# A change to a kernel

A Trainium2 kernel in raw Bass. Each change is traced through the code before it is run; then its result is given, and at the end why.

## The inputs

From the reference program:

~~~python
kernel_name = 'mk_decoder_preln_d4_seqx_r8_aa96a4'
~~~

The reference program's inputs, by name, type and shape:

~~~text
x: float32 [32, 64, 128]
ctx_1024: float32 [32, 64, 128]
L0_attn_Wq: float32 [128, 128]
L0_attn_bq: float32 [128]
L0_attn_Wk: float32 [128, 128]
L0_attn_bk: float32 [128]
L0_attn_Wv: float32 [128, 128]
L0_attn_bv: float32 [128]
L0_attn_rel_bias: float32 [31, 16]
L0_attn_Wo: float32 [128, 128]
L0_attn_bo: float32 [128]
L0_xattn_wqg: float32 [128]
L0_xattn_bqg: float32 [128]
L0_xattn_wkg: float32 [128]
L0_xattn_bkg: float32 [128]
L0_xattn_wvg: float32 [128]
L0_xattn_bvg: float32 [128]
L0_xattn_wql: float32 [128]
L0_xattn_bql: float32 [128]
L0_xattn_wkl: float32 [128]
L0_xattn_bkl: float32 [128]
L0_xattn_wvl: float32 [128]
L0_xattn_bvl: float32 [128]
L0_xattn_wp: float32 [128]
L0_xattn_bp: float32 [128]
L0_ffn_Wr: float32 [128, 8]
L0_ffn_W1: float32 [8, 128, 512]
L0_ffn_b1: float32 [8, 512]
L0_ffn_W2: float32 [8, 512, 128]
L0_ffn_b2: float32 [8, 128]
L1_attn_W_qkv: float32 [128, 3072]
L1_attn_W_o1: float32 [1024, 128]
L1_attn_W_o2: float32 [128, 128]
L1_attn_gamma: float32 [128]
L1_xattn_W_q: float32 [128, 128]
L1_xattn_W_k: float32 [128, 128]
L1_xattn_W_v: float32 [128, 128]
L1_xattn_W_o: float32 [128, 128]
L1_ffn_gate_weight: float32 [8, 128]
L1_ffn_ln_gamma: float32 [128]
L1_ffn_ln_beta: float32 [128]
L1_ffn_wi: float32 [8, 128, 512]
L1_ffn_wo: float32 [8, 512, 128]
L1_ffn_conf_w1: float32 [64, 128]
L1_ffn_conf_b1: float32 [64]
L1_ffn_conf_w2: float32 [1, 64]
L1_ffn_conf_b2: float32 [1]
L1_ffn_comp_w: float32 [1, 128]
L1_ffn_comp_b: float32 [1]
L2_attn_W_DQ: float32 [64, 8]
L2_attn_W_UQ: float32 [8, 64]
L2_attn_W_DKV: float32 [128, 8]
L2_attn_W_UKV: float32 [16, 128]
L2_attn_W_QR: float32 [64, 8]
L2_attn_W_KR: float32 [64, 8]
L2_attn_W_O: float32 [8, 8]
L2_attn_q_norm_w: float32 [8]
L2_attn_k_norm_w: float32 [8]
L2_xattn_igate_kernel: float32 [384, 4]
L2_xattn_igate_bias: float32 [4]
L2_xattn_fgate_kernel: float32 [384, 4]
L2_xattn_fgate_bias: float32 [4]
L2_xattn_outnorm_scale: float32 [128]
L2_ffn_rms_weight: float32 [128]
L2_ffn_gate_w: float32 [8, 128]
L2_ffn_w1: float32 [8, 448, 128]
L2_ffn_w2: float32 [8, 128, 448]
L2_ffn_w3: float32 [8, 448, 128]
L3_attn_Wq: float32 [128, 128]
L3_attn_Wk: float32 [128, 128]
L3_attn_Wv: float32 [128, 128]
L3_attn_Wo: float32 [128, 128]
L3_attn_bo: float32 [128]
L3_attn_rel_emb: float32 [17]
L3_xattn_Wq: float32 [128, 128]
L3_xattn_bq: float32 [128]
L3_xattn_Wk: float32 [128, 128]
L3_xattn_bk: float32 [128]
L3_xattn_Wv: float32 [128, 128]
L3_xattn_bv: float32 [128]
L3_xattn_Wo: float32 [128, 128]
L3_xattn_bo: float32 [128]
L3_ffn_n1_w: float32 [128]
L3_ffn_qkv_w: float32 [384, 128]
L3_ffn_o_w: float32 [128, 128]
L3_ffn_n2_w: float32 [128]
L3_ffn_gate_w: float32 [8, 128]
L3_ffn_up_w: float32 [512, 128]
L3_ffn_down_w: float32 [128, 512]
~~~

## The kernel

This version passes the check below. Parts that the changes do not touch are left out, as marked.

~~~python
from collections import namedtuple
from contextlib import ExitStack
import numpy as np
import concourse.bass as bass
from concourse import mybir
F32 = mybir.dt.float32
ALU = mybir.AluOpType
ACT = mybir.ActivationFunctionType
AX = mybir.AxisListType
P = 128
D = 128
B, S = 32, 64
NT = 8
HT = 4
GROUP = NT * P
NG = B * S // GROUP
HEADS, HD = 16, 8
E = 8
# ... lines 19 to 22 left out
INNER, WH = 1024, 64
# ... lines 24 to 67 left out
def lay_out(i):
# ... lines 69 to 72 left out
    def attention(name, wq, wk, wv, wo):
        small[name + "_wq"], small[name + "_wk"] = wq, wk
        small[name + "_wv"], small[name + "_wo"] = pair_columns(wv), wo
# ... lines 76 to 132 left out
    turned = w[:, :2 * INNER].reshape(D, 2 * HEADS, 2, 32)[:, :, ::-1].reshape(D, 2 * INNER)
# ... lines 134 to 148 left out
def signals(core, names):
    words = names.split()
    turns = core.turns
    first = turns.taken
    turns.taken += len(words)
    return namedtuple("Signals", words)(*core.halves[turns.half][first:turns.taken])
class Turns:
    half, taken = 1, 0
class Core:
    def __init__(self, nc, ctx, where, big):
        self.nc, self.ctx, self.where = nc, ctx, where
        self.halves = [[ctx.enter_context(nc.semaphore(f"signal_{h}_{i}")) for i in range(SIGNALS)]
# ... lines 161 to 163 left out
        self.big = {"L1_qkv": self.buf("L1_qkv", big["L1_qkv"])}
        layers = [[n for n in big if n[:3] == layer] for layer in ("L0f", "L1f", "L2f")]
        place = self.buf("experts_weights", [P, max(sum(big[n][1] for n in layer) for layer in layers)])
        for layer in layers:
            at = 0
            for n in layer:
# ... lines 170 to 175 stand in the diff
        self.hn = self.buf("hn", [P, NT, D])
        self.hT = self.buf("hT", [P, GROUP])
        self.ctx_tok = self.buf("ctx_tok", [P, NT, D])
        self.ctxT = self.buf("ctxT", [P, GROUP])
        self.q_apart = self.buf("q_apart", [P, NT, 2, 2, S])
# ... lines 181 to 190 stand in the diff
        self.decay3 = self.buf("decay3", [P, S])
        self.vx = self.buf("vx", [P, NT, 2, HEADS // 2, 2 * (HD + 1)])
        self.minus_half = self.buf("minus_half", [P, 2 * HEADS])
        self.q_of_h = self.buf("q_of_h", [P, 3 * D])
        self.v_of_h = self.buf("v_of_h", [P, D])
        self.counts = self.buf("counts", [P, E])
        self.tiny = self.buf("tiny", [P, NT, 16, E])
# ... lines 198 to 203 left out
        self.turns.half, self.turns.taken = 1 - self.turns.half, 0
# ... lines 205 to 207 left out
    def buf(self, name, shape):
        return self.ctx.enter_context(self.nc.sbuf_tensor(name, shape, F32))
    def w(self, name):
        at, n, rows = self.where[name]
        return self.small[0:rows, at:at + n]
    def room(self, k, n=1):
        return self.arena[:, k * 1024:(k + n) * 1024]
class SomeTiles(Core):
    def __init__(self, c, first, end):
        own, columns = slice(first, end), slice(first * P, end * P)
        self.nt, self.own_tiles = end - first, own
# ... lines 219 to 221 left out
        self.bias0, self.decay3, self.minus_half, self.counts = c.bias0, c.decay3, c.minus_half, c.counts
        self.scaled_bias, self.row_open, self.count_open = c.scaled_bias, c.row_open, c.count_open
# ... lines 224 to 231 stand in the diff
    ap = ap.unsqueeze(dim)
    shape = list(ap.shape)
    shape[dim] = n
    return ap.to_broadcast(shape)
def tok(t):
    return slice(t * P, (t + 1) * P)
# ... lines 238 to 241 left out
NORM = "stats moments square var_eps rstd scaled weighted ready "
def norm_vector(c, v, s, src, dst, kind="mean", weight=None, shift=None):
# ... lines 244 to 250 left out
    for t in range(c.nt):
# ... lines 252 to 257 left out
        if weight is not None:
            v.wait_ge(s.scaled, t + 1)
            v.tensor_tensor(dst[:, t], dst[:, t], weight, ALU.mult)\
                .then_inc(s.ready if shift is None else s.weighted, 1)
        if shift is not None:
            v.wait_ge(s.weighted, t + 1)
            v.tensor_tensor(dst[:, t], dst[:, t], shift, ALU.add).then_inc(s.ready, 1)
def norm_gpsimd(c, g, s, eps, kind="mean"):
    mean, var = c.moments[:, :, 0], c.moments[:, :, 1]
    g.wait_ge(s.moments, c.nt)
    if kind == "rms":
        g.tensor_tensor(c.rstd[:], mean, mean, ALU.mult).then_inc(s.square, 1)
        g.wait_ge(s.square, 1)
        g.tensor_tensor(c.rstd[:], c.rstd[:], var, ALU.add).then_inc(s.square, 1)
        g.wait_ge(s.square, 2)
        var = c.rstd[:]
# ... lines 274 to 283 stand in the diff
def turn_scalar(c, act, s, dst, half=0):
    for t in range(4 * half, 4 * half + 4):
        act.wait_ge(s.turned_ps, t + 1)
        act.copy(dst[:, tok(t)], c.ps[:, t % 4, 0:P]).then_inc(s.turned, 1)
def attention(c, n, keys_from="h", mode="plain", q_scale=1.0, exp_scale=1.0, bias=False,
# ... lines 289 to 299 stand in the diff
    if mode == "sparse":
        sp = signals(c, "row_starts top less_max summed candidates tau compared row_open open_ps count_open step "
                     "shifted_tau less_tau")
    kvT = c.hT if keys_from == "h" else c.ctxT
# ... lines 304 to 310 stand in the diff
    of_tiles = lambda half, k: c.tiny[:, 4 * half:4 * half + 4, 4 * k:4 * k + 4].rearrange("p t a b -> p t (a b)")
    sums, rms_of = (lambda t: of_tiles(t // 4, 0)[:, t % 4]), (lambda t: of_tiles(t // 4, 1)[:, t % 4])
    squares = lambda t: c.room(5)[:, (t % 4) * 256:(t % 4 + 1) * 256]
    scores_ps = lambda t: c.ps[:, 2 * (t % 2):2 * (t % 2) + 2].rearrange("p m n -> p (m n)")
    q_ps = lambda t: c.ps[:, 4 + t % 4, 0:P]
    k_ps = lambda t: c.ps[:, 4 + t % 4, P:2 * P]
    maps_ps = lambda t: c.ps[:, 4 + t % 4, 0:3 * D]
    maps = lambda t: c.room(3 + t % 4 // 2)[:, (t % 2) * 512:(t % 2) * 512 + 3 * D]
    o_ps = lambda t: c.ps[:, 6 + t % 2, 0:144]
    oT_ps = lambda t: c.ps[:, 6 + t % 2, 256:256 + P]
    y_ps = lambda t: c.ps[:, 6 + t % 2, 384:384 + P]
# ... lines 322 to 324 left out
    with nc.Block() as block:
        if loads:
            @block.sync
            def _(sp):
                for m in ("L1f_w1", "L1f_w2"):
                    sp.wait_ge(c.loaded[m], 16)
                for m in loads:
                    sp.dma_start(c.big[m][:], c.dram[m]).then_inc(c.loaded[m], 16)
        @block.tensor
# ... lines 334 to 340 stand in the diff
                    if t >= 4:
                        pe.wait_ge(s.qk_read, t - 3)
                    if mode == "latent":
# ... lines 344 to 429 left out
        def _(act):
# ... lines 431 to 443 left out
            def take_queries_and_keys(t):
                act.wait_ge(s.k_ps, t + 1)
                halves_of = lambda a: a.rearrange("p (m k) -> p m k", m=2)
                if bias:
                    if t == 0:
                        act.wait_ge(s.bias_scaled, 1)
                    for m in range(2):
                        for b in range(2):
                            last = act.activation(c.q_apart[part(b), t, m, b], q_ps(t)[part(b), part(m)],
                                                  ACT.Identity, bias=c.scaled_bias[part(b), m:m + 1],
                                                  scale=q_scale)
                    last.then_inc(s.q_ready, 1)
                    for m in range(2):
                        last = act.activation(kc[:, t, m], k_ps(t)[:, part(m)], ACT.Identity,
                                              bias=c.w(n + "_bk")[:, m:m + 1])
                    last.then_inc(s.qk_read, 1)
                    return
                for b in range(2):
                    own = c.q_apart[part(b), t, :, b]
                    if mode == "latent":
                        last = act.activation(own, halves_of(q_ps(t)[part(b)]), ACT.Identity,
                                              scale=c.w("L2a_qn")[part(b)])
# ... lines 466 to 487 left out
            def weights(k):
# ... lines 489 to 492 left out
                act.activation(buf(k), buf(k), ACT.Relu if mode == "sparse" else ACT.Exp,
                               scale=exp_scale).then_inc(s.probs_ready, 1)
            for k in range(nt + 3):
# ... lines 496 to 513 left out
                if k < nt and mode != "sparse":
                    weights(k)
        @block.gpsimd
        def _(g):
            c.begin(g)
# ... lines 519 to 525 stand in the diff
                row_starts = c.room(6)[:, 0:nt * HEADS * TOP]
                g.memset(row_starts, 1.0).then_inc(sp.row_starts, 1)
# ... lines 528 to 545 stand in the diff
                for t in tiles:
                    v.wait_ge(l.squared, t + 1)
                    v.tensor_reduce(sums(t), heads(squares(t)), AX.X, ALU.add).then_inc(l.sums, 1)
                mean, inv, work = (of_tiles(half, k) for k in range(3))
                v.wait_ge(l.sums, 4 * half + 4)
                v.tensor_scalar(mean, mean, 1.0 / HD, 1.1920929e-07, ALU.mult, ALU.add).then_inc(l.means, 1)
# ... lines 552 to 554 left out
                v.tensor_tensor(work, mean, inv, ALU.mult).then_inc(l.step, 1)
# ... lines 556 to 573 left out
            def shift(t):
# ... lines 575 to 588 left out
                src = ps
                if mode != "plain":
                    src = shaped
# ... lines 592 to 602 left out
            def add(t):
                x = c.h if rms else c.x
                v.wait_ge(s.y_ps, t + 1)
                v.tensor_tensor(x[:, t], x[:, t], y_ps(t), ALU.add).then_inc(s.y_added, 1)
                if out_bias:
                    v.wait_ge(s.y_added, t + 1)
                    v.tensor_tensor(x[:, t], x[:, t], c.w(n + "_bo"), ALU.add).then_inc(s.biased, 1)
            def less_threshold(t):
                shaped = buf(t).rearrange("p (h k) -> p h k", k=S)
                v.tensor_tensor(shaped, shaped, bcast(c.row_inv[:, t], 2, S), ALU.subtract)\
# ... lines 613 to 619 stand in the diff
                    else:
                        shift(k)
                if 0 <= k - 2 < nt:
# ... lines 623 to 635 stand in the diff
            last = v.max(out=top[:, HEADS * t + h], in_=z(t)[:, h * S:(h + 1) * S])
        last.then_inc(sp.top, 1)
    v.wait_ge(sp.top, c.nt)
    v.tensor_copy(of_head, top[:, :, 0]).then_inc(s.max_ready, 1)
    v.wait_ge(s.max_ready, 1)
    v.tensor_tensor(top, top, bcast(of_head, 2, TOP), ALU.subtract).then_inc(sp.less_max, 1)
# ... lines 642 to 668 left out
def sort_rows(c, v, step, t, z):
# ... lines 670 to 672 left out
    src, at = spare[1], 0
# ... lines 674 to 676 left out
    while k <= S:
        j = k // 2
        while j >= 1:
            dst = spare[at % 2]
# ... lines 681 to 690 left out
            src = dst
            j //= 2
        k *= 2
    sums = spare[at % 2]
    v.tensor_tensor_scan(sums, c.room(1), src, 0.0, ALU.mult, ALU.add).then_inc(step, 1)
    v.wait_ge(step, done + at + 1)
    v.scalar_tensor_tensor(out=shaped(src), in0=shaped(sums), scalar=-1.0,
# ... lines 698 to 700 left out
    v.tensor_reduce(c.row_inv[:, t], shaped(src), AX.X, ALU.max).then_inc(step, 1)
    v.wait_ge(step, done + at + 3)
# ... lines 703 to 711 stand in the diff
    vT = [c.room(2)[:, i * 512:(i + 1) * 512] for i in range(2)]
    score = c.room(3)[:, 0:512].rearrange("p (b m e) -> p b m e", b=2, e=32)
    score_ps = c.ps[:, 0:2, 0:256].rearrange("p b (m e) -> p b m e", e=32)
    row = c.tiny[:, 0].rearrange("p a b -> p (a b)")
# ... lines 716 to 719 left out
    with nc.Block() as block:
        @block.tensor
        def _(pe):
            pe.wait_ge(s.q_ready, 2)
# ... lines 724 to 748 left out
            last.then_inc(s.y_ps, 1)
        @block.scalar
        def _(act):
            for i, n in enumerate(SETS):
                act.activation(vT[i], c.ctxT[:], ACT.Identity, bias=c.w("L0x_bv" + n),
                               scale=c.w("L0x_wv" + n)).then_inc(s.v_ready, 1)
            act.wait_ge(s.shifted, 1)
            act.activation(score, score, ACT.Exp, scale=D ** -0.5).then_inc(s.exp_ready, 1)
            for m in range(4):
                act.wait_ge(s.turned_ps, m + 1)
                act.copy(blocks_of[:, m * 512:(m + 1) * 512], c.ps[:, 2 + m]).then_inc(s.turned, 1)
# ... lines 760 to 775 stand in the diff
                v.wait_ge(s.q_scaled, i + 1)
                v.tensor_tensor(q[i], q[i], bcast(c.w("L0x_bq" + n), 1, HT), ALU.add).then_inc(s.q_ready, 1)
            v.wait_ge(s.scores_ps, 1)
            v.tensor_reduce(stat(0), score_ps, AX.X, ALU.max).then_inc(s.max_ready, 1)
            v.wait_ge(s.max_ready, 1)
            v.tensor_tensor(score, score_ps, bcast(stat(0), 3, 32), ALU.subtract).then_inc(s.shifted, 1)
            v.wait_ge(s.exp_ready, 1)
# ... lines 783 to 793 left out
            v.wait_ge(s.y_ps, 1)
            y = c.att[:]
            v.scalar_tensor_tensor(out=y, in0=c.ps[:, 6].rearrange("p (t d) -> p t d", t=HT), scalar=2.0,
                                   in1=bcast(c.w("L0x_wp"), 1, HT), op0=ALU.mult, op1=ALU.mult)\
                .then_inc(s.doubled, 1)
            v.wait_ge(s.doubled, 1)
# ... lines 800 to 805 stand in the diff
    v.wait_ge(s.logits_ps, NT)
    v.tensor_copy(T[:, :, 0], c.ps[:, bank, 0:NT * E].rearrange("p (t e) -> p t e", t=NT))\
# ... lines 808 to 816 left out
def experts(c, n, top, gated):
# ... lines 818 to 827 stand in the diff
    tiles_of = lambda i: range(HT * (i // E), HT * (i // E) + HT)
    hidden = lambda i: c.room(2 * (i % 2), 2)[0:width].rearrange("p (c n) -> p c n", c=chunks)
    act_buf = lambda k: c.room(4)[0:width, (k % 2) * 512:(k % 2 + 1) * 512]
    T = c.tiny
    wT = c.room(5)[0:E]
    ps_small = 7
    with nc.Block() as block:
# ... lines 835 to 841 stand in the diff
                          c.w(n + ("_wr" if n == "L0f" else "_gate")), start=True, stop=True)\
                    .then_inc(s.logits_ps, 1)
            def up(i):
                tokens = c.hT[:, 512 * (i // E):512 * (i // E) + 512]
                for j in range(chunks):
# ... lines 847 to 849 left out
                    if gated:
                        for w, bank, sig in (("w1", 0, s.up_ps), ("w3", 2, s.gate_ps)):
                            if k >= 2:
                                pe.wait_ge(s.hidden_ready, k - 1)
# ... lines 854 to 900 left out
        def _(act):
            for half in range(2):
                turn_scalar(c, act, s, c.hT, half)
            def activate(i):
                for j in range(chunks):
# ... lines 906 to 911 left out
                    else:
# ... lines 913 to 919 left out
                        else:
                            act.activation(out, c.ps[:, k % 4], ACT.Gelu).then_inc(s.hidden_ready, 1)
# ... lines 922 to 925 left out
            if n == "L0f":
                for half in range(2):
                    act.wait_ge(s.wT_ps, 4 * half + 4)
                    act.copy(wT[:, half * 512:(half + 1) * 512], c.ps[0:E, 6 - half]).then_inc(s.wT_ready, 1)
            for i in range(1, PASSES):
                activate(i)
# ... lines 932 to 945 stand in the diff
                    norm_vector(c, v, r, c.h, c.hn, "mean", c.w(n + "_gamma"), c.w(n + "_beta"))
                v.tensor_tensor(c.x[:], c.x[:], c.h[:], ALU.add).then_inc(s.base, 1)
            route_vector(c, v, s, top, ps_small)
# ... lines 949 to 1006 left out
            if n == "L0f":
                v.wait_ge(s.rank_ps, NT)
                for t in range(NT):
                    v.tensor_tensor(c.x[:, t], c.x[:, t], c.ps[:, 7 - t // 4, tok(t % 4)], ALU.add)\
                        .then_inc(s.base, 1)
            if gated:
                hide(0)
            for i in range(PASSES):
                if gated and i + 1 < PASSES:
                    hide(i + 1)
                v.wait_ge(s.down_ps, i + 1)
                for q, t in enumerate(tiles_of(i)):
                    if i % E == 0:
                        v.wait_ge(s.base, t + 1 if n == "L0f" else 1)
                    else:
                        v.wait_ge(s.added, HT * (i - 1) + q + 1)
# ... lines 1023 to 1036 stand in the diff
    sines = lambda k: c.room((2, 8)[k])
    values = lambda t: c.room((3, 7)[t % 2])
# ... lines 1039 to 1041 left out
    with nc.Block() as block:
        @block.sync
        def _(sp):
            for m in ("L0f_w1", "L0f_w2"):
                sp.wait_ge(c.loaded[m], 16)
            for m in ("L1f_w1", "L1f_w2"):
                sp.dma_start(c.big[m][:], c.dram[m]).then_inc(c.loaded[m], 16)
# ... lines 1049 to 1055 stand in the diff
                if t > 0 or k > 0:
                    pe.wait_ge(s.by_sin, 2 * t + k)
                if t > 0:
                    pe.wait_ge(s.scored, t)
# ... lines 1060 to 1064 left out
                last.then_inc(s.plain_ps, 1)
# ... lines 1066 to 1131 left out
        def _(act):
            for half in range(NT // 4):
                turn_scalar(c, act, s, c.hT, half)
            for k in range(NT + 1):
# ... lines 1136 to 1146 left out
                for j in range(2):
                    act.wait_ge(s.probsT_ps, 2 * t + j + 1)
                    if t > 0:
                        act.wait_ge(s.o_ps, t)
                    act.copy(probsT[:, j * 512:(j + 1) * 512], c.ps[:, 4 + j]).then_inc(s.probsT_ready, 1)
                act.wait_ge(s.o_ps, t + 1)
                if t > 0:
                    act.wait_ge(s.mid_ps, t)
                for u in range(2):
                    act.copy(outT[:, u * 512:(u + 1) * 512], c.ps[:, 6 + u]).then_inc(s.o_ready, 1)
                act.wait_ge(s.mid_ps, t + 1)
                act.activation(c.oT[:, tok(t)], c.ps[:, 6, 0:P], ACT.Relu).then_inc(s.mid_ready, 1)
                act.wait_ge(s.y_ps, t + 1)
                act.copy(c.att[:, t], c.ps[:, 7, 0:P]).then_inc(s.y_ready, 1)
# ... lines 1161 to 1174 stand in the diff
                if t > 0:
                    v.wait_ge(s.scores_ps, t)
                    if k == 0:
                        v.wait_ge(s.q_rotated, t)
                v.tensor_tensor(cos(room), cos(banks(0)), bcast(c.w("rope_cos"), 1, 2 * CH), ALU.mult)\
                    .then_inc(s.by_cos, 1)
                v.tensor_tensor(cos(sines(k)), cos(banks(2)), bcast(c.w("rope_sin"), 1, 2 * CH), ALU.mult)\
                    .then_inc(s.by_sin, 1)
                if k == 1:
                    v.wait_ge(s.by_cos, 2 * t + 2)
                    v.wait_ge(s.by_sin, 2 * t + 2)
                    v.tensor_tensor(roomk, roomk, sines(1), ALU.add).then_inc(s.k_rotated, 1)
            def soften(t):
                v.wait_ge(s.scores_ps, t + 1)
                if t > 0:
                    v.wait_ge(s.probsT_ps, 2 * t)
                v.tensor_tensor(cos(probs), cos(banks(0)), bcast(c.w("causal"), 1, HEADS), ALU.add)\
                    .then_inc(s.scored, 1)
                v.wait_ge(s.scored, t + 1)
                v.tensor_reduce(c.row_max[:, t], cos(probs), AX.X, ALU.max).then_inc(s.max_ready, 1)
                v.wait_ge(s.max_ready, t + 1)
                v.tensor_tensor(cos(probs), cos(probs), bcast(c.row_max[:, t], 2, S), ALU.subtract)\
                    .then_inc(s.shifted, 1)
                v.wait_ge(s.exp_ready, t + 1)
                v.tensor_reduce(c.row_max[:, t], cos(probs), AX.X, ALU.add).then_inc(s.sum_ready, 1)
                v.wait_ge(s.sum_ready, t + 1)
                v.reciprocal(c.row_inv[:, t], c.row_max[:, t]).then_inc(s.inv_ready, 1)
# ... lines 1202 to 1221 stand in the diff
    H4, W = 4, 32
    T = lambda i: c.tiny[:, :, i, 0:H4]
    gates = c.tiny[:, :, 0]
# ... lines 1225 to 1228 left out
    stats = c.room(6)[:, 0:NT * H4 * 6].rearrange("p (t h k) -> p t h k", t=NT, k=6)
    moments = c.room(6)[:, 512:512 + NT * H4 * 2].rearrange("p (t h k) -> p t h k", t=NT, k=2)
    eps = c.room(6)[:, 768:768 + NT * H4].rearrange("p (t h) -> p t h", t=NT)
    rstd = c.room(6)[:, 896:896 + NT * H4].rearrange("p (t h) -> p t h", t=NT)
    hs = c.att[:].rearrange("p t (h d) -> p t h d", d=W)
    values = c.room(7, 2).rearrange("p (t b d) -> p t b d", t=NT, b=2)
    with nc.Block() as block:
        @block.sync
        def _(sp):
            for b in range(2):
                for u in range(2):
                    sp.dma_start(values[part(u), :, b], c.context[c.group, part(b), c.own_tiles]).then_inc(s.values, 16)
# ... lines 1241 to 1247 stand in the diff
                    last = pe.matmul(c.ps[:, 7, t * 8:t * 8 + 8], src[:, tok(t)], c.w(f"L2x_g{m}"),
                                     start=(m == 0), stop=(m == 2))
                last.then_inc(s.gates_ps, 1)
            pe.wait_ge(s.turned, NT)
# ... lines 1252 to 1258 left out
            pe.wait_ge(s.log_f, 1)
# ... lines 1260 to 1289 left out
        def _(act):
            for half in range(2):
                turn_scalar(c, act, s, c.hT, half)
            act.wait_ge(s.magnitude, 1)
            act.activation(T(1), T(1), ACT.Exp).then_inc(s.exp_ready, 1)
            act.wait_ge(s.exp_ready, 1)
            act.activation(T(1), T(1), ACT.Ln, bias=1.0).then_inc(s.log_ready, 1)
            act.wait_ge(s.shifted, 1)
            act.activation(weights, weights, ACT.Exp).then_inc(s.weights_ready, 1)
            act.wait_ge(s.top, 1)
            act.activation(T(7), T(6), ACT.Exp, scale=-1.0).then_inc(s.floor_exp, 1)
            for k in range(4):
                act.wait_ge(s.CT_ps, k + 1)
                act.copy(CT[:, k * 512:(k + 1) * 512], c.ps[:, 4 + k]).then_inc(s.CT_ready, 1)
# ... lines 1304 to 1318 stand in the diff
            v.wait_ge(s.gates_ready, 1)
            forget, enter = gates[:, :, 4:8], gates[:, :, 0:4]
            v.scalar_tensor_tensor(out=T(1), in0=forget, scalar=-1.0, in1=forget, op0=ALU.mult, op1=ALU.min)\
                .then_inc(s.magnitude, 1)
            v.tensor_scalar(T(2), forget, 0.0, None, ALU.min).then_inc(s.floor, 1)
            v.wait_ge(s.floor, 1)
            v.wait_ge(s.log_ready, 1)
            v.tensor_tensor(T(3), T(2), T(1), ALU.subtract).then_inc(s.log_f, 1)
# ... lines 1327 to 1329 left out
            v.tensor_tensor(T(4), enter, T(13), ALU.subtract).then_inc(s.input, 1)
# ... lines 1331 to 1377 left out
            for t in range(NT):
                for h in range(H4):
                    v.wait_ge(s.head_stats, t * H4 + h + 1)
                    v.bn_aggr(moments[:, t, h], stats[:, t, h]).then_inc(s.head_moments, 1)
# ... lines 1382 to 1387 left out
            for t in range(NT):
                last = v.tensor_tensor(hs[:, t], hs[:, t], bcast(rstd[:, t], 2, W), ALU.mult)
            last.then_inc(s.scaled_heads, 1)
            v.wait_ge(s.scaled_heads, 1)
# ... lines 1392 to 1397 stand in the diff
    s = signals(c, NORM + TURN + "logits_ps logits_ready top_ready less_max exps total inv prob "
                "two eps_added eps_inv factor up_ps hidden_ready down_ps y_ready added")
    T = c.tiny
    hidden = c.room(0, 2).rearrange("p (c n) -> p c n", c=HC)
    with nc.Block() as block:
        @block.tensor
        def _(pe):
            turn_tensor(c, pe, s.ready, s, c.hn)
            for t in range(HT):
                pe.wait_ge(s.turned, t + 1)
                pe.matmul(c.ps[:, 7, t * E:(t + 1) * E], c.hT[:, tok(t)], c.w("L3f_gate"), start=True,
                          stop=True).then_inc(s.logits_ps, 1)
            for j in range(HC):
                pe.matmul(c.ps[:, j], c.w("L3f_up")[:, j * P:(j + 1) * P], c.hT[:], start=True,
                          stop=True).then_inc(s.up_ps, 1)
            pe.wait_ge(s.hidden_ready, HC)
            for t in range(HT):
                for j in range(HC):
                    last = pe.matmul(c.ps[:, 4, tok(t)], hidden[:, j, tok(t)],
                                     c.w("L3f_down")[:, j * D:(j + 1) * D], start=(j == 0), stop=(j == HC - 1))
                last.then_inc(s.down_ps, 1)
        @block.scalar
        def _(act):
            turn_scalar(c, act, s, c.hT)
            act.wait_ge(s.less_max, 1)
            act.activation(T[:, :, 2], T[:, :, 2], ACT.Exp).then_inc(s.exps, 1)
            for j in range(HC):
                act.wait_ge(s.up_ps, j + 1)
                act.activation(hidden[:, j], c.ps[:, j], ACT.Silu).then_inc(s.hidden_ready, 1)
        @block.gpsimd
        def _(g):
            c.begin(g)
            norm_gpsimd(c, g, s, 1e-6, "rms")
# ... lines 1431 to 1464 left out
    c.turns.half = 1
# ... lines 1466 to 1468 left out
        def _(sp):
            sp.dma_start(c.small[:], dram_small).then_inc(s.small, 16)
            sp.dma_start(c.big["L1_qkv"][:], dram_big["L1_qkv"]).then_inc(c.loaded["L1_qkv"], 16)
        @block.gpsimd
        def _(g):
            g.memset(c.minus_half[:], -0.5).then_inc(s.constants, 1)
            g.memset(c.counts[:], 0.0).then_inc(s.constants, 1)
            g.memset(c.q_apart[:].rearrange("p t m b q -> p (t m b q)"), 0.0).then_inc(s.constants, 1)
            g.memset(c.vx[:].rearrange("p t b j n -> p (t b j n)"), 0.0).then_inc(s.constants, 1)
            g.wait_ge(s.constants, 4)
            for u in range(2):
                g.memset(c.vx[part(u)].rearrange("p t b j n -> p (t b j) n")[:, :, u * 9 + HD], 1.0)\
                    .then_inc(s.constants, 1)
        @block.tensor
        def _(pe):
            pe.wait_ge(s.small, 16)
            for k in range(S):
                for b in range(2):
                    last = pe.matmul(c.ps[part(b), k // 16, (k % 16) * 32:(k % 16) * 32 + 17],
                                     c.w("distance_onehot")[:, 63 - k:127 - k], c.w("distance_table"),
                                     start=True, stop=True)
            last.then_inc(s.tables_ps, 1)
            for i, (a, b) in enumerate((("dq", "uq"), ("dkv", "uk"), ("kr", "qr"), ("dkv", "uv"))):
                last = pe.matmul(c.ps[:, 4, i * P:(i + 1) * P], c.w("L2a_" + a), c.w("L2a_" + b),
                                 start=True, stop=True)
            last.then_inc(s.maps_ps, 1)
        @block.vector
        def _(v):
            v.wait_ge(s.tables_ps, 1)
            table = c.ps[:, 0:4].rearrange("p b (k n) -> p b k n", n=32)
            by_head = c.bias0[:].rearrange("p (h k) -> p h k", k=S)
            for q in range(4):
                v.tensor_copy(by_head[:, :, q * 16:(q + 1) * 16].rearrange("p h k -> p k h"),
                              table[:, q, :, 0:HEADS])
                v.tensor_copy(c.decay3[:, q * 16:(q + 1) * 16], table[:, q, :, HEADS])
            v.wait_ge(s.maps_ps, 1)
            for i in range(3):
                v.tensor_tensor(c.q_of_h[:, i * D:(i + 1) * D], c.ps[:, 4, i * P:(i + 1) * P],
                                c.w("head_block"), ALU.mult)
            v.tensor_tensor(c.v_of_h[:], c.ps[:, 4, 3 * P:4 * P], c.w("head_block_pairs"), ALU.mult)\
                .then_inc(s.maps, 1)
def load_group(c, x_dram, ctx_dram, big_dram, i):
# ... lines 1511 to 1516 stand in the diff
            sp.dma_start(c.x[:], x_dram[i]).then_inc(s.x, 16)
            sp.dma_start(c.ctx_tok[:], ctx_dram[i]).then_inc(s.ctx, 16)
            sp.dma_start(c.big["L0f_w1"][:], big_dram["L0f_w1"]).then_inc(c.loaded["L0f_w1"], 16)
            sp.dma_start(c.big["L0f_w2"][:], big_dram["L0f_w2"]).then_inc(c.loaded["L0f_w2"], 16)
            sp.wait_ge(s.x, 16)
            sp.wait_ge(s.ctx, 16)
        @block.tensor
        def _(pe):
            pe.wait_ge(s.ctx, 16)
            for t in range(NT):
                pe.transpose(c.ps[:, t // 4, tok(t % 4)], c.ctx_tok[:, t], c.w("ident")).then_inc(s.ctxT_ps, 1)
        @block.scalar
        def _(act):
            act.wait_ge(s.ctxT_ps, NT)
            for k in range(NT // 4):
                act.copy(c.ctxT[:, k * 512:(k + 1) * 512], c.ps[:, k]).then_inc(s.ctxT, 1)
# ... lines 1533 to 1538 stand in the diff
    s = signals(c, "out")
    with nc.Block() as block:
        @block.sync
        def _(sp):
            sp.dma_start(out_dram[i], c.x[:]).then_inc(s.out, 16)
            sp.wait_ge(s.out, 16)
        @block.gpsimd
        def _(g):
            c.begin(g)
# ... lines 1548 to 1551 left out
        def _(g):
            c.begin(g)
            for s in c.per_group:
                g.sem_clear(s)
def by_halves(c, sub_layer, *options):
    for k in range(NT // HT):
        sub_layer(SomeTiles(c, k * HT, (k + 1) * HT), *options)
STAGES = {
# ... lines 1560 to 1563 left out
    "L1x": lambda c: attention(c, "L1x", "ctx", exp_scale=HD ** -0.5),
    "L1f": lambda c: experts(c, "L1f", 1, False),
    "L2a": lambda c: attention(c, "L2a", mode="latent", exp_scale=HD ** -0.5, loads=("L2f_w1", "L2f_w3", "L2f_w2")),
# ... lines 1567 to 1573 stand in the diff
def decoder(nc, x, context, small, big, out, where, stages=tuple(STAGES), groups=NG):
    with ExitStack() as ctx:
        c = Core(nc, ctx, where, {n: a.shape for n, a in big.items()})
        c.dram = big
        c.loaded = {n: ctx.enter_context(nc.semaphore("loaded_" + n)) for n in big}
# ... lines 1579 to 1604 left out
~~~

## The check

Each version is built for the chip and then run in the instruction-level simulator with its race detector on. The run must end, and the outputs must be finite and agree with the reference within bounds. A version can fail by a data race, a semaphore race, a deadlock, NaN or inf, wrong values, a read of memory that it has not written, or a refusal by the build. The simulator fills memory that was never written with NaN and refuses most reads of bytes that still belong to an earlier tile.

## Change 1, to the kernel above

~~~diff
--- before.py
+++ after.py
@@ -170,6 +170,7 @@
                 rows, cols = big[n]
                 self.big[n] = place[0:rows, at:at + cols]
                 at += cols
+        self.experts_place = place
         self.nt, self.own_tiles = NT, slice(0, NT)
         self.x = self.buf("x", [P, NT, D])
         self.h = self.buf("h", [P, NT, D])
@@ -181,10 +182,10 @@
         self.scaled_bias = self.buf("scaled_bias", [P, 2])
         self.oT = self.buf("oT", [P, GROUP])
         self.att = self.buf("att", [P, NT, D])
-        self.stats = self.buf("stats_buf", [P, NT, 6])
-        self.moments = self.buf("moments_buf", [P, NT, 2])
-        self.var_eps = self.buf("var_eps_buf", [P, NT])
-        self.rstd = self.buf("rstd_buf", [P, NT])
+        self.norm_places = [(self.buf(f"stats_{k}", [P, NT, 6]), self.buf(f"moments_{k}", [P, NT, 2]),
+                             self.buf(f"var_eps_{k}", [P, NT]), self.buf(f"rstd_{k}", [P, NT]))
+                            for k in range(2)]
+        self.stats, self.moments, self.var_eps, self.rstd = self.norm_places[0]
         self.row_max = self.buf("row_max", [P, NT, HEADS])
         self.row_inv = self.buf("row_inv", [P, NT, HEADS])
         self.bias0 = self.buf("bias0", [P, HEADS * S])
@@ -224,8 +225,8 @@
         self.x, self.h, self.hn, self.att = c.x[:, own], c.h[:, own], c.hn[:, own], c.att[:, own]
         self.ctx_tok, self.vx, self.q_apart = c.ctx_tok[:, own], c.vx[:, own], c.q_apart[:, own]
         self.hT, self.ctxT, self.oT = c.hT[:, columns], c.ctxT[:, columns], c.oT[:, columns]
-        self.stats, self.moments = c.stats[:, own], c.moments[:, own]
-        self.var_eps, self.rstd = c.var_eps[:, own], c.rstd[:, own]
+        self.norm_places = [[a[:, own] for a in places] for places in c.norm_places]
+        self.stats, self.moments, self.var_eps, self.rstd = self.norm_places[0]
         self.row_max, self.row_inv = c.row_max[:, own], c.row_inv[:, own]
         self.tiny, self.index = c.tiny[:, own], c.index[:, own]
 def bcast(ap, dim, n):
@@ -274,10 +275,33 @@
     g.tensor_scalar(c.var_eps[:], var, eps, None, ALU.add).then_inc(s.var_eps, 1)
     g.wait_ge(s.var_eps, 1)
     g.tensor_tensor(c.rstd[:], c.var_eps[:], c.minus_half[:, 0:c.nt], ALU.pow).then_inc(s.rstd, 1)
+UNIT_NORM = "stats moments var_eps rstd normed"
+def unit_norm(c, k):
+    places = c.norm_places[k]
+    names = ["stats_of", "moments_of", "var_eps_of", "rstd_of"] + UNIT_NORM.split()
+    return namedtuple("UnitNorm", names)(*places, *signals(c, UNIT_NORM))
+def measure(v, m, src, u, n=1):
+    for t in range(u * n, u * n + n):
+        v.bn_stats(m.stats_of[:, t], src[:, t]).then_inc(m.stats, 1)
+    for t in range(u * n, u * n + n):
+        v.wait_ge(m.stats, t + 1)
+        v.bn_aggr(m.moments_of[:, t], m.stats_of[:, t]).then_inc(m.moments, 1)
+def invert(c, g, m, u, n=1):
+    own = slice(u * n, u * n + n)
+    g.wait_ge(m.moments, u * n + n)
+    g.tensor_scalar(m.var_eps_of[:, own], m.moments_of[:, own, 1], 1e-5, None, ALU.add).then_inc(m.var_eps, 1)
+    g.wait_ge(m.var_eps, u + 1)
+    g.tensor_tensor(m.rstd_of[:, own], m.var_eps_of[:, own], c.minus_half[:, 0:n], ALU.pow).then_inc(m.rstd, 1)
+def scale(v, m, src, dst, u, n=1):
+    v.wait_ge(m.rstd, u + 1)
+    for t in range(u * n, u * n + n):
+        v.tensor_scalar(dst[:, t], src[:, t], m.moments_of[:, t, 0:1], m.rstd_of[:, t:t + 1],
+                        ALU.subtract, ALU.mult).then_inc(m.normed, 1)
 TURN = "turned_ps turned "
 def turn_tensor(c, pe, ready, s, src, half=0, bank_free=None):
     for t in range(4 * half, 4 * half + 4):
-        pe.wait_ge(ready, t + 1)
+        if ready is not None:
+            pe.wait_ge(ready, t + 1)
         if half > 0:
             pe.wait_ge(bank_free, t - 3)
         pe.transpose(c.ps[:, t % 4, 0:P], src[:, t], c.w("ident")).then_inc(s.turned_ps, 1)
@@ -289,11 +313,13 @@
               out_bias=False, rms=False, loads=()):
     nc, nt = c.nc, c.nt
     c.turn_over()
-    s = signals(c, NORM + TURN + "k_ps v_ps q_ready kx_ready vx_ready scores_ps factored scored "
+    s = signals(c, TURN + "k_ps v_ps q_ready kx_ready vx_ready scores_ps factored scored "
                 "max_ready shifted probs_ready probsT_ps probsT_ready o_ps inv_ready att_ready oT_ps "
                 "oT_ready y_ps y_added biased values_read qk_read bias_scaled")
     if rms:
         r = signals(c, NORM)
+    else:
+        following = unit_norm(c, 1)
     if mode == "latent":
         l = signals(c, "maps_ps copied squared sums means root step q_normed k_normed k_weighted "
                     "keys_ready")
@@ -304,7 +330,9 @@
     kc = c.room(2)[:, 0:nt * P].rearrange("p (t m k) -> p t m k", t=nt, m=2)
     kx = lambda t: c.room(t % 2)
     if mode == "sparse":
-        buf = lambda t: c.room((3, 4, 5, 8)[t])
+        places = [c.room(k) for k in (3, 4, 5, 8)]
+        places += [c.experts_place[:, k * 1024:(k + 1) * 1024] for k in range(nt - 4)]
+        buf = lambda t: places[t]
     else:
         buf = lambda t: c.room(3 + t % 3)
     probsT = lambda t: c.room(6 + t % 2)
@@ -334,7 +362,7 @@
         def _(pe):
             for half in range(nt // 4):
                 tiles = range(4 * half, 4 * half + 4)
-                turn_tensor(c, pe, r.ready if rms else s.ready, s, c.hn if rms else c.h, half,
+                turn_tensor(c, pe, r.ready if rms else None, s, c.hn if rms else c.h, half,
                             s.values_read)
                 for t in tiles:
                     pe.wait_ge(s.turned, t + 1)
@@ -519,7 +547,6 @@
             if bias:
                 g.tensor_scalar(c.scaled_bias[:], c.w(n + "_bq"), q_scale, None, ALU.mult)\
                     .then_inc(s.bias_scaled, 1)
-            norm_gpsimd(c, g, s, 1e-5)
             if rms:
                 norm_gpsimd(c, g, r, 1e-6, "rms")
             if mode == "sparse":
@@ -528,18 +555,21 @@
                 g.wait_ge(sp.row_starts, 1)
                 g.memset(row_starts.rearrange("p (r k) -> p r k", k=TOP)[:, :, 0], 0.0)\
                     .then_inc(sp.row_starts, 1)
-            for t in range(nt):
+            def spread_keys(t):
                 g.wait_ge(s.qk_read, t + 1)
                 if t >= 2:
                     g.wait_ge(s.scores_ps, t - 1)
                 g.tensor_tensor(kx(t).rearrange("p (m h k) -> p m h k", m=2, k=S), bcast(kc[:, t], 2, HEADS // 2),
                                 bcast(bcast(c.w("head_of_row"), 2, S), 1, 2), ALU.mult)\
                     .then_inc(s.kx_ready, 1)
+            for k in range(nt + 4):
+                if k < nt:
+                    spread_keys(k)
+                if not rms and 0 <= k - 4 < nt:
+                    invert(c, g, following, k - 4)
         @block.vector
         def _(v):
-            norm_vector(c, v, s, c.x, c.h)
             if rms:
-                v.wait_ge(s.ready, nt)
                 norm_vector(c, v, r, c.h, c.hn, "rms", c.w(n + "_n1"))
             for half in range(nt // 4 if mode == "latent" else 0):
                 tiles = range(4 * half, 4 * half + 4)
@@ -613,7 +643,7 @@
                     .then_inc(sp.less_tau, 1)
             if mode == "sparse":
                 thresholds(c, v, s, sp, buf)
-            for k in range(nt + 3):
+            for k in range(nt + 4):
                 if k < nt:
                     if mode == "sparse":
                         less_threshold(k)
@@ -623,13 +653,18 @@
                     normalise(k - 2)
                 if 0 <= k - 3 < nt:
                     add(k - 3)
+                    if not rms:
+                        v.wait_ge(s.biased if out_bias else s.y_added, k - 2)
+                        measure(v, following, c.x, k - 3)
+                if not rms and 0 <= k - 4 < nt:
+                    scale(v, following, c.x, c.h, k - 4)
 def thresholds(c, v, s, sp, z):
     by_row = lambda a: a.rearrange("p (r k) -> p r k", k=TOP)
     count = c.nt * HEADS * TOP
-    top, sums = by_row(c.room(2)[:, 512:512 + count]), by_row(c.room(0)[:, 0:count])
+    top, sums = by_row(c.room(7)[:, 0:count]), by_row(c.room(0)[:, 0:count])
     of_head = c.row_max[:].rearrange("p t h -> p (t h)")
     tau = c.row_inv[:].rearrange("p t h -> p (t h)")
-    open_rows = c.tiny[:, 0, 0:8].rearrange("p a b -> p (a b)")
+    open_rows = c.tiny[:, 0].rearrange("p a b -> p (a b)")
     for t in range(c.nt):
         v.wait_ge(s.scored, t + 1)
         for h in range(HEADS):
@@ -703,9 +738,10 @@
 def channel_attention(c):
     nc = c.nc
     c.turn_over()
-    s = signals(c, NORM + "q_scaled q_ready k_scaled k_ready v_ready scores_ps max_ready shifted "
+    s = signals(c, "q_scaled q_ready k_scaled k_ready v_ready scores_ps max_ready shifted "
                 "exp_ready sum_ready inv_ready weights_ready spread turned_ps turned y_ps doubled summed "
                 "biased")
+    following = unit_norm(c, 1)
     SETS = "gl"
     q = [c.room(0)[:, i * 512:(i + 1) * 512].rearrange("p (t d) -> p t d", t=HT) for i in range(2)]
     k = [c.room(1)[:, i * 512:(i + 1) * 512].rearrange("p (t d) -> p t d", t=HT) for i in range(2)]
@@ -760,16 +796,14 @@
         @block.gpsimd
         def _(g):
             c.begin(g)
-            norm_gpsimd(c, g, s, 1e-5)
             for i, n in enumerate(SETS):
                 g.tensor_tensor(k[i], c.ctx_tok[:], bcast(c.w("L0x_wk" + n), 1, HT), ALU.mult)\
                     .then_inc(s.k_scaled, 1)
                 g.wait_ge(s.k_scaled, i + 1)
                 g.tensor_tensor(k[i], k[i], bcast(c.w("L0x_bk" + n), 1, HT), ALU.add).then_inc(s.k_ready, 1)
+            invert(c, g, following, 0, HT)
         @block.vector
         def _(v):
-            norm_vector(c, v, s, c.x, c.h)
-            v.wait_ge(s.ready, HT)
             for i, n in enumerate(SETS):
                 v.tensor_tensor(q[i], c.h[:], bcast(c.w("L0x_wq" + n), 1, HT), ALU.mult)\
                     .then_inc(s.q_scaled, 1)
@@ -800,6 +834,9 @@
             v.tensor_tensor(c.x[:], c.x[:], y, ALU.add).then_inc(s.summed, 1)
             v.wait_ge(s.summed, 1)
             v.tensor_tensor(c.x[:], c.x[:], bcast(c.w("L0x_bp"), 1, HT), ALU.add).then_inc(s.biased, 1)
+            v.wait_ge(s.biased, 1)
+            measure(v, following, c.x, 0, HT)
+            scale(v, following, c.x, c.h, 0, HT)
 ROUTE = "logits_ps logits_ready top_ready index_ready index_f gap gap_exp denominator first second "
 def route_vector(c, v, s, top, bank):
     T = c.tiny
@@ -818,10 +855,11 @@
     nc = c.nc
     twice = n != "L0f"
     c.turn_over()
-    s = signals(c, NORM + TURN + ROUTE + "up_ps gate_ps hidden_ready activated down_ps added base "
+    s = signals(c, TURN + ROUTE + "up_ps gate_ps hidden_ready activated down_ps added base "
                 "total prob onehot rank_ps ranked kept counted picked weights_ready wT_ps wT_ready counts_ps")
     if twice:
         r = signals(c, NORM)
+    following = unit_norm(c, 1)
     src = c.hn if twice else c.h
     chunks, width = (I2C, IC) if gated else (HC, P)
     PASSES = 2 * E
@@ -835,7 +873,7 @@
         @block.tensor
         def _(pe):
             for half in range(2):
-                turn_tensor(c, pe, (r if twice else s).ready, s, src, half, s.turned)
+                turn_tensor(c, pe, r.ready if twice else None, s, src, half, s.turned)
             for t in range(NT):
                 pe.wait_ge(s.turned, t + 1)
                 pe.matmul(c.ps[:, ps_small, t * E:(t + 1) * E], c.hT[:, tok(t)],
@@ -932,14 +970,13 @@
         @block.gpsimd
         def _(g):
             c.begin(g)
-            norm_gpsimd(c, g, s, 1e-5)
             if twice:
                 norm_gpsimd(c, g, r, 1e-6 if gated else 1e-5, "rms" if gated else "mean")
+            for half in range(2):
+                invert(c, g, following, half, HT)
         @block.vector
         def _(v):
-            norm_vector(c, v, s, c.x, c.h)
             if twice:
-                v.wait_ge(s.ready, NT)
                 if gated:
                     norm_vector(c, v, r, c.h, c.hn, "rms", c.w(n + "_rms"))
                 else:
@@ -1023,14 +1060,19 @@
                     v.scalar_tensor_tensor(out=c.x[:, t], in0=c.ps[:, 4 + i % 2, tok(q)],
                                            scalar=T[:, t, 3, (i % E):(i % E) + 1], in1=c.x[:, t], op0=ALU.mult,
                                            op1=ALU.add).then_inc(s.added, 1)
+                if i % E == E - 1:
+                    v.wait_ge(s.added, HT * (i + 1))
+                    measure(v, following, c.x, i // E, HT)
+                if i in (E, PASSES - 1):
+                    scale(v, following, c.x, c.h, i // E - (i == E), HT)
 def rotary_attention(c):
     nc = c.nc
     n = "L1a"
     c.turn_over()
-    s = signals(c, NORM + TURN + "plain_ps turned_cols_ps by_cos by_sin q_rotated k_rotated v_ps v_ready scores_ps "
+    s = signals(c, TURN + "plain_ps turned_cols_ps by_cos by_sin q_rotated k_rotated v_ps v_ready scores_ps "
                 "scored max_ready shifted exp_ready sum_ready inv_ready probs_ready probsT_ps "
-                "probsT_ready o_ps o_ready mid_ps mid_ready y_ps y_ready added")
-    r = signals(c, NORM)
+                "probsT_ready o_ps o_ready mid_ps mid_ready y_ps y_ready weighted added")
+    own, following = unit_norm(c, 0), unit_norm(c, 1)
     w = c.big["L1_qkv"]
     CH = INNER // P
     roomq, roomk = c.room(0), c.room(1)
@@ -1049,7 +1091,7 @@
         @block.tensor
         def _(pe):
             for half in range(NT // 4):
-                turn_tensor(c, pe, s.ready, s, c.h, half, s.turned)
+                turn_tensor(c, pe, None, s, c.h, half, s.turned)
             pe.wait_ge(s.turned, NT)
             pe.wait_ge(c.loaded["L1_qkv"], 16)
             def project(t, k):
@@ -1161,14 +1203,16 @@
         @block.gpsimd
         def _(g):
             c.begin(g)
-            norm_gpsimd(c, g, s, 1e-5)
-            for k in range(NT):
-                g.wait_ge(s.by_sin, 2 * k + 1)
-                g.tensor_tensor(roomq, roomq, sines(0), ALU.add).then_inc(s.q_rotated, 1)
-            norm_gpsimd(c, g, r, 1e-5)
+            for k in range(NT + 4):
+                if k < NT:
+                    g.wait_ge(s.by_sin, 2 * k + 1)
+                    g.tensor_tensor(roomq, roomq, sines(0), ALU.add).then_inc(s.q_rotated, 1)
+                if 0 <= k - 2 < NT:
+                    invert(c, g, own, k - 2)
+                if 0 <= k - 3 < NT:
+                    invert(c, g, following, k - 3)
         @block.vector
         def _(v):
-            norm_vector(c, v, s, c.x, c.h)
             def rotate(t, k):
                 room = (roomq, roomk)[k]
                 v.wait_ge(s.plain_ps, 2 * t + k + 1)
@@ -1202,20 +1246,31 @@
                 v.wait_ge(s.inv_ready, t + 1)
                 v.tensor_tensor(cos(probs), cos(probs), bcast(c.row_inv[:, t], 2, S), ALU.mult)\
                     .then_inc(s.probs_ready, 1)
-            for t in range(NT + 1):
-                if t > 0:
-                    soften(t - 1)
-                if t < NT:
-                    rotate(t, 0)
-                    rotate(t, 1)
-            v.wait_ge(s.y_ready, NT)
-            norm_vector(c, v, r, c.att, c.hn, "mean", c.w("L1_gamma"))
-            v.wait_ge(r.ready, NT)
-            v.tensor_tensor(c.x[:], c.x[:], c.hn[:], ALU.add).then_inc(s.added, 1)
+            for k in range(NT + 5):
+                if 0 <= k - 1 < NT:
+                    soften(k - 1)
+                if k < NT:
+                    rotate(k, 0)
+                    rotate(k, 1)
+                if 0 <= k - 2 < NT:
+                    v.wait_ge(s.y_ready, k - 1)
+                    measure(v, own, c.att, k - 2)
+                t = k - 3
+                if 0 <= t < NT:
+                    scale(v, own, c.att, c.hn, t)
+                    v.wait_ge(own.normed, t + 1)
+                    v.tensor_tensor(c.hn[:, t], c.hn[:, t], c.w("L1_gamma"), ALU.mult).then_inc(s.weighted, 1)
+                    v.wait_ge(s.weighted, t + 1)
+                    v.tensor_tensor(c.x[:, t], c.x[:, t], c.hn[:, t], ALU.add).then_inc(s.added, 1)
+                    v.wait_ge(s.added, t + 1)
+                    measure(v, following, c.x, t)
+                if 0 <= k - 4 < NT:
+                    scale(v, following, c.x, c.h, k - 4)
 def matrix_lstm(c):
     nc = c.nc
     c.turn_over()
-    s = signals(c, NORM + TURN + "gates_ps gates_ready magnitude exp_ready log_ready floor log_f "
+    following = unit_norm(c, 1)
+    s = signals(c, TURN + "gates_ps gates_ready magnitude exp_ready log_ready floor log_f "
                 "decay_ps decay input spread level_ps masked max_ready shifted weights_ready top floor_exp "
                 "qk_ps qk_weighted sum_ready absolute least eps_added inv_ready CT_ps CT_ready o_ps normed "
                 "values head_stats head_moments head_eps head_rstd centred scaled_heads gained added")
@@ -1241,7 +1296,7 @@
         @block.tensor
         def _(pe):
             for half in range(2):
-                turn_tensor(c, pe, s.ready, s, c.h, half, s.turned)
+                turn_tensor(c, pe, None, s, c.h, half, s.turned)
             for t in range(NT):
                 pe.wait_ge(s.turned, t + 1)
                 for m, src in enumerate((c.hT, c.ctxT, c.ctxT)):
@@ -1304,15 +1359,14 @@
         @block.gpsimd
         def _(g):
             c.begin(g)
-            norm_gpsimd(c, g, s, 1e-5)
             g.wait_ge(s.head_moments, NT * H4)
             g.tensor_scalar(eps, moments[:, :, :, 1], 1e-6, None, ALU.add).then_inc(s.head_eps, 1)
             g.wait_ge(s.head_eps, 1)
             g.tensor_tensor(rstd, eps, c.minus_half[:, 0:NT * H4].rearrange("p (t h) -> p t h", t=NT),
                             ALU.pow).then_inc(s.head_rstd, 1)
+            invert(c, g, following, 0, NT)
         @block.vector
         def _(v):
-            norm_vector(c, v, s, c.x, c.h)
             v.wait_ge(s.gates_ps, NT)
             v.tensor_tensor(gates, c.ps[:, 7, 0:NT * 8].rearrange("p (t n) -> p t n", t=NT),
                             bcast(c.w("L2x_gb"), 1, NT), ALU.add).then_inc(s.gates_ready, 1)
@@ -1392,6 +1446,9 @@
             v.tensor_tensor(c.att[:], c.att[:], bcast(c.w("L2x_on"), 1, NT), ALU.mult).then_inc(s.gained, 1)
             v.wait_ge(s.gained, 1)
             v.tensor_tensor(c.x[:], c.x[:], c.att[:], ALU.add).then_inc(s.added, 1)
+            v.wait_ge(s.added, 1)
+            measure(v, following, c.x, 0, NT)
+            scale(v, following, c.x, c.h, 0, NT)
 def gated_mlp(c):
     nc = c.nc
     c.turn_over()
@@ -1511,6 +1568,7 @@
     nc = c.nc
     c.turn_over()
     s = signals(c, "x ctx ctxT_ps ctxT")
+    following = unit_norm(c, 1)
     with nc.Block() as block:
         @block.sync
         def _(sp):
@@ -1533,6 +1591,12 @@
         @block.gpsimd
         def _(g):
             c.begin(g)
+            invert(c, g, following, 0, NT)
+        @block.vector
+        def _(v):
+            v.wait_ge(s.x, 16)
+            measure(v, following, c.x, 0, NT)
+            scale(v, following, c.x, c.h, 0, NT)
 def store_group(c, out_dram, i):
     nc = c.nc
     c.turn_over()
@@ -1567,7 +1631,7 @@
     "L2x": matrix_lstm,
     "L2f": lambda c: experts(c, "L2f", 2, True),
     "L3a": lambda c: attention(c, "L3a", mode="decay", exp_scale=HD ** -0.5, out_bias=True),
-    "L3x": lambda c: by_halves(c, attention, "L3x", "ctx", "sparse", HD ** -0.5, 1.0, True, True),
+    "L3x": lambda c: attention(c, "L3x", "ctx", mode="sparse", q_scale=HD ** -0.5, bias=True, out_bias=True),
     "L3f": lambda c: (attention(c, "L3f", mode="causal", exp_scale=HD ** -0.5, rms=True),
                       by_halves(c, gated_mlp)),
 }
~~~

### Trace

1. The diff in order.
- `experts_place` names the shared expert weight buffer.
- `norm_places` gives two sets of stats, moments, var_eps and rstd. `SomeTiles` slices both.
- `unit_norm`, `measure`, `invert` and `scale` split the norm into Vector, GpSimd and Vector parts. `turn_tensor` may skip its `ready` wait.
- `attention`: the opening norm goes, and a `following` norm of `c.x` into `c.h` enters the tile loops. Sparse `buf` spans rooms 3, 4, 5, 8 and `experts_place`.
- `thresholds`: `top` moves to room 7 and `open_rows` widens to 128.
- `channel_attention`, `experts`, `rotary_attention`, `matrix_lstm` and `load_group` each end with a norm for the next sub-layer.
- `STAGES`: L3x runs once over 8 tiles instead of twice over 4.

2. Size of the new norm set: 48 + 16 + 8 + 8 = 80 fp32, or 320 bytes per partition. That is small, and the full total is not printed.

3. Does each `c.h` have a writer before its first read? `load_group` waits `s.x` at 16, runs `measure(v, following, c.x, 0, NT)`, then scales into `c.h`. With n = 8, u = 0, `invert` waits moments 8 and raises `rstd` to 1, and `scale` waits 1. `minus_half` has 32 columns, so `[:, 0:8]` fits. The first sub-layer finds `h` written in the preceding block.

4. `channel_attention` on a half: n = 4. Stats reach 4, moments reach 4, `invert` waits 4, `scale` waits rstd 1. GpSimd places `invert` after both `k_ready` increments, so the keys are not held back. The Vector queue reads `q` from `c.h` long before the closing `scale` rewrites it.

5. `experts`: passes 0 to 15. At i = 7 Vector waits `added` 32 and measures tiles 0 to 3. At i = 8 it scales u = 1 - 1 = 0, with rstd 1. At i = 15 it waits `added` 64, measures tiles 4 to 7, and scales u = 1 with rstd 2. GpSimd inverts half 0 on moments 4 and half 1 on moments 8. The counts agree. For L0f, `c.h` feeds the transposes, whose results the router and the first pass already needed, so the write at i = 8 comes after them.

6. `rotary_attention`: could the GpSimd loop block Vector? Trip k = 2: GpSimd waits `by_sin` 5, rotates queries of tile 2, then `invert(own, 0)` waits own moments 1. Vector at k = 2 softens 1 (q_rotated 2 already given), rotates tile 2 (by_sin 5 and 6), and measures tile 0. Trip k = 3: Vector softens 2, rotates 3, measures own 1, scales own 0 with rstd 1, then adds and measures following 0. GpSimd waits by_sin 7, inverts own 1, then following 0. Vector's k = 4 needs following rstd 1, which has been requested by then. At the end GpSimd's k = 11 handles following 7 while Vector scales it at its own k = 11; Vector's last index is NT + 4 = 12, so `k - 4` also reaches 7. No cycle among these two queues; PE's order is left out.

7. `matrix_lstm`: `invert` follows `head_rstd`, and Vector needs `head_rstd` before its final `added`. That order is the useful one, and n = 8 gives moments 8, rstd 1.

8. Ordinary `attention`, nt = 8: GpSimd at k = 4 issues `spread_keys(4)` and then `invert(0)`, waiting moments 1. Vector reaches `add(0)` and `measure(0)` at its k = 3, after `shift(3)`. `shift(3)` needs only keys 0 to 3, and those were spread. At GpSimd's k = 5, key 5 follows moments 1; Vector's k = 4 needs only key 4. The four-tile lag suits a Vector loop that interleaves shift and add.

9. Sparse addresses at nt = 8: `kc` now takes room 2 columns 0 to 1023, so the old `top` at 512 would have collided; it moved to room 7. The half version's top took 512 columns or fewer from column 512; at nt = 8 room 7 gives 1024. The value of `TOP` is left out. Room 7 is also `probsT` for odd tiles, but probabilities come after the thresholds. `open_rows` has 16 × 8 = 128 entries, matching 8 × 16 heads. The `buf` list holds 4 rooms plus `range(nt - 4)` = 4 blocks, so 8 places. The width of `experts_place` is not printed in full.

10. Does the same GpSimd loop suit sparse mode, where Vector does not interleave? The Vector code runs `thresholds(c, v, s, sp, buf)` before `for k in range(nt + 4)`. Inside it, `for t in range(c.nt): v.wait_ge(s.scored, t + 1)` asks for `scored` 8 now, and `v.wait_ge(sp.top, c.nt)` follows. No `add` or `measure` is issued before `thresholds` ends.

11. GpSimd by hand for L3x, `rms` False, nt = 8:
- k = 0 to 3: `spread_keys(0)` to `spread_keys(3)`; `k - 4` is negative. `kx_ready` reaches 4.
- k = 4: `spread_keys(4)` waits `qk_read` 5 and `scores_ps` 3, and `kx_ready` reaches 5. Then `invert(c, g, following, 0)` executes `g.wait_ge(m.moments, 1)`.
- k = 5 would issue `spread_keys(5)`, but the wait stands before it in the same queue.

12. Who raises `following.moments`? Only `measure`, called in the Vector loop at k = 3 after `add(0)`, which is after `thresholds`. Vector inside `thresholds` passes t = 0 to 4 and stops at t = 5 on `scored` 6. The sixth score tile is the product with `kx(5)`, in room 1, whose bytes for tile 5 only `spread_keys(5)` writes. The PE and scoring lines are left out, but scores of tile 5 have no other key source in the printed code, and `kx_ready` has no other producer printed. So Vector waits for scores 6, scores wait for GpSimd's sixth key tile, GpSimd waits for moments 1, and moments wait for Vector. Separate queues do not help, since the Trainium skill states that Vector and GpSimd queues are strict FIFO.

13. Would the former half call have escaped? With nt = 4 all four spreads occur at k = 0 to 3, before the first invert at k = 4. The cycle comes from combining the single 8-tile call with the interleaved invert, and both are in this diff.

14. Forecast weighing: the earlier stages' new waits close on the printed counts, and `experts_place` width and the unseen `spare` rooms of `sort_rows` stay open but show no fault. The circular wait in L3x holds on every schedule, before any threshold is computed and before any output of the first group is stored. The run is expected to stop there with GpSimd on `moments` 1 and Vector on `scored` 6.

Verdict before the run: it deadlocks (chance of passing: 4 in 100).

### Result

The version deadlocked.

~~~text
DeadlockException: Deadlock detected!
simulate(): machine quiescent with 30 timeline(s) still parked — deadlock:
  core 0 I-10263: parked on SemWait { wait: SyncWait { sync_type: semaphore, id: 107, ant_name: Some("signal_0_7"), wait_mode: sem_ge_imm, wait_value: Some(6), wait_reg: None }, receive_overhead_ns: 8 }
  core 0 I-10365: parked on SemWait { wait: SyncWait { sync_type: semaphore, id: 127, ant_name: Some("signal_0_27"), wait_mode: sem_ge_imm, wait_value: Some(1), wait_reg: None }, receive_overhead_ns: 35 }
[cut]
~~~

## Trying a fix

Steps 10 to 12 found this fault. Counting names, `signal_0_27` at 1 is `following.moments`, GpSimd's wait; `signal_0_7` at 6 is `scores_ps`, the sixth score tile. The message is cut. A repair can issue all eight spreads before `invert` in sparse mode only.

~~~diff
--- before.py
+++ after.py
@@ -563,9 +563,10 @@
                                 bcast(bcast(c.w("head_of_row"), 2, S), 1, 2), ALU.mult)\
                     .then_inc(s.kx_ready, 1)
-            for k in range(nt + 4):
+            lag = nt if mode == "sparse" else 4
+            for k in range(nt + lag):
                 if k < nt:
                     spread_keys(k)
-                if not rms and 0 <= k - 4 < nt:
-                    invert(c, g, following, k - 4)
+                if not rms and 0 <= k - lag < nt:
+                    invert(c, g, following, k - lag)
         @block.vector
         def _(v):
~~~

With `lag` 8, `kx_ready` can reach 8 before GpSimd waits for `moments`; `spread_keys` waits only for `qk_read` and earlier `scores_ps`. The eight inverts then meet Vector's closing loop one by one, and other modes keep their order. No count or space changes. The remaining risk is what the deadlock hid: the tensor queue's left-out order at eight sparse tiles, and the `spare` rooms of `sort_rows`. Chance of passing: 82 in 100.

The patched version passed the check.

The pass confirms that the circular wait in L3x is gone and that nothing it hid fails the check; the patched version was not run on a chip. The patch cures the fault. It gives up no overlap, since in sparse mode no `measure` can run before `thresholds` has all eight tiles. Two GpSimd loops, all spreads and then all inverts, in sparse mode would serve as well.

## Why change 1 failed

The rule comes from the code, joined with a skill page. Semaphore waits stand in program order on each queue, and the Trainium skill's PSUM page calls the VectorE and GpSimdE queues strict FIFO. So a wait for work of a later phase holds back every key tile behind it.

In the first kernel no `invert` stood in this loop, and L3x ran with `nt` = 4.

A chip would hang too, because the cycle is in the program's own semaphore waits.

The trace in hindsight. The forecast was right. Steps 10 to 12 decided it, and step 13 rightly says that four tiles alone would have escaped.

Step 6 is false in "GpSimd's k = 11 handles following 7": `invert(c, g, following, k - 3)` reaches 7 at k = 10, and k = 11 inverts nothing. Its no-cycle result stands.

Steps 12 and 14 put Vector on `scored` 6. The scoring lines are left out, and the message shows only a wait for 6 on what counts as `scores_ps`, so Vector's exact stop is a guess.

The patched version's pass settles the open doubts about the `sort_rows` rooms, and the order in `rotary_attention` and plain attention, for the simulator only.

To carry over. When work that waits on a later phase is interleaved into a producer's loop with a fixed lag, check each mode and tile count: if the consumer needs all tiles before that phase, the first such wait must stand after the last tile is produced.
